# A change to a kernel

A Trainium2 kernel in Tile. Each change is traced through the code before it is run; then its result is given, and at the end why.

## The kernel

This version passes the check below.

~~~python
from contextlib import ExitStack
import concourse.bass as bass
import concourse.tile as tile
from concourse import mybir
from concourse.masks import make_identity
from concourse._compat import with_exitstack
F32 = mybir.dt.float32
I32 = mybir.dt.int32
AF = mybir.ActivationFunctionType
ALU = mybir.AluOpType
AX = mybir.AxisListType
@with_exitstack
def recurrent_moe_kernel(
    ctx: ExitStack,
    tc: tile.TileContext,
    x: bass.AP,
    W_in: bass.AP,
    b_in: bass.AP,
    W_g: bass.AP,
    b_g: bass.AP,
    W_out: bass.AP,
    b_out: bass.AP,
    wg: bass.AP,
    w1: bass.AP,
    w2: bass.AP,
    w3: bass.AP,
    sw1: bass.AP,
    sw2: bass.AP,
    sw3: bass.AP,
    out: bass.AP,
):
    nc = tc.nc
    P = 128
    B, S, D = x.shape
    N = B * S
    SD = W_g.shape[1]
    E = wg.shape[0]
    H = w1.shape[2]
    K = 4
    G = 8
    EG = E // G
    LG = 4
    EPS = 1e-5
    CAP = max(1, int(1.25 * N * K / E))
    SLOTS = E * CAP
    NJ = N // P
    CT = 4
    CW = CT * P
    NC = N // CW
    RT = 8
    NR = NJ // RT
    KD = D // P
    KH = H // P
    XR = D + E + 1
    TR = RT * P
    EJ = CAP // P
    EP = CAP + P
    FIRST = 2 * P
    FM = 72
    FS, FG = 32, 64
    BIG = 1.0e30
    GONE = -3.0e38
    x_f = x.rearrange("b s d -> (b s) d")
    out_f = out.rearrange("b s d -> (b s) d")
    PSUM = bass.MemoryType.PSUM
    dram = ctx.enter_context(tc.tile_pool(name="dram", bufs=1, space=bass.MemoryType.DRAM))
    keep = ctx.enter_context(tc.tile_pool(name="keep", bufs=1))
    wpool = ctx.enter_context(tc.tile_pool(name="wpool", bufs=2))
    ps_tp = ctx.enter_context(tc.tile_pool(name="ps_tp", bufs=2, space=PSUM))
    ps_mm = ctx.enter_context(tc.tile_pool(name="ps_mm", bufs=4, space=PSUM))
    ps_o = ctx.enter_context(tc.tile_pool(name="ps_o", bufs=2, space=PSUM))
    xd_d = dram.tile([FIRST + E * EP, XR], F32, name="xd_d")
    y_d = dram.tile([N + CAP, D], F32, name="y_d")
    ident = keep.tile([P, P], F32, name="ident")
    make_identity(nc, ident)
    used = keep.tile([P, E, EJ], I32, name="used")
    start = keep.tile([1, E, EJ], I32, name="start")
    last = keep.tile([1, 2, E], I32, name="last")
    dump = keep.tile([P, EJ], F32, name="dump")
    s_all = keep.tile([P, NJ, D], F32, name="s_all")
    def mm(ps, pairs):
        for i, (lhsT, rhs) in enumerate(pairs):
            nc.tensor.matmul(ps, lhsT, rhs, start=(i == 0), stop=(i == len(pairs) - 1))
    def apart(key, ins):
        tc.declare_no_dep(ins.ins, group=key, reason="different rows")
        tc.add_to_no_dep_group(key, ins.ins)
    def chunk(rows, c):
        r, h = divmod(c, RT // CT)
        return rows[r * TR : (r + 1) * TR, :].rearrange("(p j) d -> p j d", j=RT)[:, h * CT : (h + 1) * CT, :]
    def load_expert(e):
        w = wpool.tile([P, 3, KD, H], F32, tag="w", name=f"w_{e}")
        for i, src in enumerate((w1, w3, w2)):
            nc.sync.dma_start(out=w[:, i], in_=src[e].rearrange("(k p) h -> p k h", p=P))
        return w
    def glu_hidden(pool, w_a, w_b, xT, n, name):
        hT = pool.tile([P, KH, CW], F32, tag="hT", name=f"hT_{name}")
        for m in range(KH):
            cols = slice(m * P, (m + 1) * P)
            pa = ps_mm.tile([P, CW], F32, tag="mm", name=f"pa_{name}_{m}")
            mm(pa[:, :n], [(w_a[:, k, cols], xT[:, k, :n]) for k in range(KD)])
            pb = ps_mm.tile([P, CW], F32, tag="mm", name=f"pb_{name}_{m}")
            mm(pb[:, :n], [(w_b[:, k, cols], xT[:, k, :n]) for k in range(KD)])
            a = pool.tile([P, CW], F32, tag="silu", name=f"a_{name}_{m}")
            nc.scalar.activation(a[:, :n], pa[:, :n], AF.Silu)
            nc.vector.tensor_tensor(hT[:, m, :n], a[:, :n], pb[:, :n], ALU.mult)
        return hT
    def transpose_in(src, j, p0, p1):
        for k, ps in enumerate((p0, p1)):
            nc.tensor.transpose(ps[:, j * P : (j + 1) * P], src[:, k * P : (k + 1) * P], ident)
    ET = mybir.EngineType
    engines = {ET.PE, ET.DVE, ET.Activation, ET.SP}
    with tc.tile_pool(name="ab", bufs=1) as ab, tc.tile_pool(name="xp", bufs=4) as xp, tc.tile_pool(
        name="rt", bufs=2
    ) as rt, tc.tile_pool(name="sh", bufs=2) as sh, tc.manual_schedule(engines=engines):
        xts, stats, xnT, states = {}, {}, {}, {}
        def load_x(r):
            xt = xp.tile([P, RT, XR], F32, tag="xt", name=f"xt_{r}")
            rows = x_f[r * TR : (r + 1) * TR, :].rearrange("(p j) d -> p j d", j=RT)
            for h in range(0, RT, CT):
                nc.sync.dma_start(out=xt[:, h : h + CT, 0:D], in_=rows[:, h : h + CT, :])
            xts[r] = xt
        load_x(0)
        wg_n = ab.tile([E, D], F32, name="wg_n")
        nc.scalar.dma_start(out=wg_n, in_=wg)
        Win = sh.tile([P, KH, CW], F32, tag="hT", name="Win")[:, :, 0 : D + SD]
        nc.scalar.dma_start(out=Win, in_=W_in.rearrange("(k p) c -> p k c", p=P))
        Wg_e = ab.tile([P, KD, SD], F32, name="Wg_e")
        nc.scalar.dma_start(out=Wg_e, in_=W_g[0:D, :].rearrange("(k p) c -> p k c", p=P))
        Wg_s = ab.tile([SD, SD], F32, name="Wg_s")
        nc.scalar.dma_start(out=Wg_s, in_=W_g[D : D + SD, :])
        bin_e = ab.tile([P, KD], F32, name="bin_e")
        bin_s = ab.tile([SD, 1], F32, name="bin_s")
        fb = ab.tile([P, 1], F32, name="fb")
        with nc.allow_non_contiguous_dma(reason="a bias, once"):
            nc.scalar.dma_start(out=bin_e, in_=b_in[0:D].rearrange("(k p) -> p k", p=P))
            nc.scalar.dma_start(out=bin_s, in_=b_in[D : D + SD].rearrange("(p o) -> p o", o=1))
            nc.scalar.dma_start(out=fb[FS : FS + SD, :], in_=b_in[D : D + SD].rearrange("(p o) -> p o", o=1))
            nc.scalar.dma_start(out=fb[FG : FG + SD, :], in_=b_g.rearrange("(p o) -> p o", o=1))
        load_x(1)
        sw = ab.tile([P, 3, KD, H], F32, name="sw")
        for i, src in enumerate((sw1, sw3, sw2)):
            nc.sync.dma_start(out=sw[:, i], in_=src.rearrange("(k p) h -> p k h", p=P))
        Wo_e = sh.tile([P, CT, D], F32, tag="zt", name="Wo_e")[:, 0:KD, :]
        nc.scalar.dma_start(out=Wo_e, in_=W_out[0:D, :].rearrange("(k p) c -> p k c", p=P))
        bo = ab.tile([1, D], F32, name="bo")
        nc.scalar.dma_start(out=bo, in_=b_out.rearrange("(o d) -> o d", o=1))
        Wo_s = ab.tile([SD + 1, D], F32, name="Wo_s")
        nc.scalar.dma_start(out=Wo_s[0:SD, :], in_=W_out[D : D + SD, :])
        nhalf = ab.tile([P, RT], F32, name="nhalf")
        nc.vector.memset(nhalf, -0.5)
        ones = ab.tile([P, P], F32, name="ones")
        nc.vector.memset(ones, 1.0)
        tri = ab.tile([P, P], F32, name="tri")
        nc.vector.memset(tri, 1.0)
        nc.gpsimd.affine_select(
            out=tri, in_=tri, compare_op=ALU.is_gt, fill=0.0, base=0, pattern=[[1, P]], channel_multiplier=-1
        )
        eoff = ab.tile([P, E], F32, name="eoff")
        nc.gpsimd.iota(eoff, [[EP, E]], base=FIRST + CAP, channel_multiplier=0, allow_small_or_imprecise_dtypes=True)
        tok_f = ab.tile([P, NR, RT], F32, name="tok_f")
        nc.gpsimd.iota(
            tok_f, [[TR, NR], [1, RT]], base=0, channel_multiplier=RT, allow_small_or_imprecise_dtypes=True
        )
        at = ab.tile([P, EJ], F32, name="at")
        nc.gpsimd.iota(at, [[P, EJ]], base=0, channel_multiplier=1, allow_small_or_imprecise_dtypes=True)
        nc.vector.tensor_scalar(dump, at, float(N), None, ALU.add)
        ahead = ab.tile([1, E, EJ], F32, name="ahead")
        nc.gpsimd.iota(ahead, [[EP, E], [P, EJ]], base=P, channel_multiplier=0, allow_small_or_imprecise_dtypes=True)
        smask = ab.tile([P, E, RT], F32, name="smask")
        nc.vector.memset(smask, 1.0)
        nc.vector.memset(smask[:, :, 0:1], 0.0)
        hole = ab.tile([P, XR], F32, name="hole")
        nc.vector.memset(hole, 0.0)
        nc.scalar.dma_start(
            out=y_d[N : N + CAP, :].rearrange("(i p) d -> p i d", p=P),
            in_=hole[:, 0:D].unsqueeze(1).to_broadcast([P, EJ, D]),
        )
        nc.scalar.dma_start(out=xd_d[FIRST - P : FIRST, :], in_=hole)
        Gts, Sis = [], []
        for i in range(2):
            Gts.append(ab.tile([SD, TR], F32, name=f"Gt_{i}"))
            Sis.append(ab.tile([SD + 1, TR], F32, name=f"Si_{i}"))
            nc.gpsimd.memset(Sis[i], 1.0)
        Wf = ab.tile([P, KD, FM], F32, name="Wf")
        Wio = ab.tile([P, KD, D], F32, name="Wio")
        WiT = sh.tile([P, CT, D], F32, tag="zt", name="WiT")[:, 0:KD, :]
        WiTs = ab.tile([SD, D], F32, name="WiTs")
        def feature_weights():
            nc.vector.memset(Wf, 0.0)
            pw = ps_tp.tile([P, CW], F32, tag="tp", name="pw")
            for k in range(KD):
                nc.tensor.transpose(pw[:, k * E : (k + 1) * E], wg_n[:, k * P : (k + 1) * P], ident[:E, :E])
            nc.vector.tensor_copy(Wf[:, :, 0:E], pw[:, : KD * E].rearrange("p (k e) -> p k e", k=KD))
            nc.vector.tensor_copy(Wf[:, :, FS : FS + SD], Win[:, :, D : D + SD])
            for m in range(KD):
                pi = ps_tp.tile([P, CW], F32, tag="tp", name=f"pi_{m}")
                for k in range(KD):
                    nc.tensor.transpose(pi[:, k * P : (k + 1) * P], Win[:, k, m * P : (m + 1) * P], ident)
                nc.vector.tensor_copy(WiT[:, m, :], pi[:, 0:D])
            pi = ps_tp.tile([P, CW], F32, tag="tp", name="pi_s")
            for k in range(KD):
                nc.tensor.transpose(pi[:SD, k * P : (k + 1) * P], Win[:, k, D : D + SD], ident)
            nc.vector.tensor_copy(WiTs, pi[:SD, 0:D])
            for k in range(KD):
                ds = slice(k * P, (k + 1) * P)
                pg = ps_o.tile([P, 2, D], F32, tag="o", name=f"pwg_{k}")
                mm(
                    pg[:, 0, 0:SD],
                    [(WiT[:, m, ds], Wg_e[:, m, :]) for m in range(KD)] + [(WiTs[:, ds], Wg_s)],
                )
                nc.vector.tensor_copy(Wf[:, k, FG : FG + SD], pg[:, 0, 0:SD])
            pb_ = ps_o.tile([P, 2, D], F32, tag="o", name="pgb")
            mm(
                pb_[FG : FG + SD, 0, 0:1],
                [(Wg_e[:, m, :], bin_e[:, m : m + 1]) for m in range(KD)] + [(Wg_s, bin_s)],
            )
            nc.vector.tensor_scalar(
                fb[FG : FG + SD, :], pb_[FG : FG + SD, 0, 0:1], fb[FG : FG + SD, :], 0.5, ALU.add, ALU.mult
            )
        def out_weights():
            for k in range(KD):
                ds = slice(k * P, (k + 1) * P)
                pg = ps_o.tile([P, 2, D], F32, tag="o", name=f"pwo_{k}")
                mm(pg[:, 0, :], [(WiT[:, m, ds], Wo_e[:, m, :]) for m in range(KD)])
                nc.vector.tensor_copy(Wio[:, k, :], pg[:, 0, :])
            pb_ = ps_o.tile([P, 2, D], F32, tag="o", name="pob")
            mm(pb_[0:1, 0, :], [(bin_e[:, m : m + 1], Wo_e[:, m, :]) for m in range(KD)])
            nc.vector.tensor_tensor(bo, bo, pb_[0:1, 0, :], ALU.add)
            nc.scalar.dma_start(out=Wo_s[SD : SD + 1, :], in_=bo)
        def scale(r):
            xt = xts[r]
            st6 = xp.tile([P, RT, 6], F32, tag="st6", name=f"st6_{r}")
            mv = xp.tile([P, RT, 2], F32, tag="mv", name=f"mv_{r}")
            for j in range(RT):
                nc.vector.bn_stats(st6[:, j, :], xt[:, j, 0:D])
                nc.vector.bn_aggr(mv[:, j, :], st6[:, j, :])
            rstd = xp.tile([P, RT], F32, tag="rstd", name=f"rstd_{r}")
            nc.vector.tensor_scalar(rstd, mv[:, :, 1], EPS, None, ALU.add)
            nc.gpsimd.tensor_tensor(rstd, rstd, nhalf, ALU.pow)
            stats[r] = mv, rstd
        def norm(r):
            xt = xts[r]
            mv, rstd = stats.pop(r)
            for j in range(RT):
                nc.vector.tensor_scalar(
                    xt[:, j, 0:D], xt[:, j, 0:D], mv[:, j, 0:1], rstd[:, j : j + 1], ALU.subtract, ALU.mult
                )
        def to_features(r, h):
            xt = xts[r]
            xT = xnT[r, h] = xp.tile([P, KD, CW], F32, tag="xnT", name=f"xnT_{r}_{h}")
            p0 = ps_tp.tile([P, CW], F32, tag="tp", name=f"xp0_{r}_{h}")
            p1 = ps_tp.tile([P, CW], F32, tag="tp", name=f"xp1_{r}_{h}")
            for j in range(CT):
                transpose_in(xt[:, h * CT + j, 0:D], j, p0, p1)
            nc.scalar.copy(xT[:, 0, :], p0)
            nc.vector.tensor_copy(xT[:, 1, :], p1)
        def features(r, h):
            xT = xnT[r, h]
            pf = ps_mm.tile([P, CW], F32, tag="mm", name=f"pf_{r}_{h}")
            mm(pf[:FM, :], [(Wf[:, k, :], xT[:, k, :]) for k in range(KD)])
            lT = sh.tile([E, CW], F32, tag="lT", name=f"lT_{r}_{h}")
            nc.scalar.copy(lT, pf[0:E, :])
            def by_time(t):
                return t[0:SD, :].rearrange("s (p j) -> s j p", j=RT)[:, h * CT : (h + 1) * CT, :]
            nc.scalar.activation(
                by_time(Sis[r % 2]),
                pf[FS : FS + SD, :].rearrange("s (j p) -> s j p", j=CT),
                AF.Identity,
                bias=fb[FS : FS + SD, :],
            )
            nc.scalar.activation(
                by_time(Gts[r % 2]),
                pf[FG : FG + SD, :].rearrange("s (j p) -> s j p", j=CT),
                AF.Tanh,
                bias=fb[FG : FG + SD, :],
                scale=0.5,
            )
            return lT
        def logits(lg, lT, h):
            for j in range(CT):
                nc.tensor.transpose(lg[:, h * CT + j, :], lT[:, j * P : (j + 1) * P], ident[:E, :E])
        def recur(r):
            g, s = Gts[r % 2], Sis[r % 2][0:SD, :]
            nc.vector.tensor_scalar(g, g, 0.5, 0.5, ALU.mult, ALU.add)
            nc.vector.scalar_tensor_tensor(s, g, 1.0, s, ALU.subtract, ALU.mult)
            first = (r * TR) % S == 0
            before = 0.0 if first else Sis[(r - 1) % 2][0:SD, TR - 1 : TR]
            nc.vector.tensor_tensor_scan(s, g, s, before, ALU.mult, ALU.subtract)
        def project(r, j):
            st = Sis[r % 2][0 : SD + 1, :].rearrange("s (p j) -> s j p", j=RT)
            po = ps_o.tile([P, 2, D], F32, tag="o", name=f"po_{r}_{j}")
            for i in range(2):
                h, jj = divmod(j + i, CT)
                tk = slice(jj * P, (jj + 1) * P)
                mm(
                    po[:, i, :],
                    [(xnT[r, h][:, k, tk], Wio[:, k, :]) for k in range(KD)] + [(st[:, j + i, :], Wo_s)],
                )
            nc.scalar.copy(s_all[:, r * RT + j : r * RT + j + 2, :], po)
        wide = [P, RT, E]
        def choose(r, lg):
            xt = xts[r]
            gs = rt.tile([P, RT, G], F32, tag="gs", name=f"gs_{r}")
            nc.vector.tensor_reduce(gs, lg.rearrange("p j (g i) -> p j g i", g=G), AX.X, ALU.max)
            g8 = rt.tile([P, RT, 8], F32, tag="g8", name=f"g8_{r}")
            for j in range(RT):
                nc.vector.max(g8[:, j, :], gs[:, j, :])
            nc.vector.memset(g8[:, :, LG:8], -GONE)
            gb = rt.tile([P, RT, G], F32, tag="gb", name=f"gb_{r}")
            for j in range(RT):
                nc.vector.match_replace(gb[:, j, :], g8[:, j, :], gs[:, j, :], GONE)
            nc.vector.tensor_scalar(gb, gb, GONE, -BIG, ALU.is_gt, ALU.mult)
            ml = rt.tile(wide, F32, tag="ml", name=f"ml_{r}")
            nc.vector.tensor_tensor(
                ml.rearrange("p j (g i) -> p j g i", g=G),
                lg.rearrange("p j (g i) -> p j g i", g=G),
                gb.unsqueeze(3).to_broadcast([P, RT, G, EG]),
                ALU.add,
            )
            v8 = rt.tile([P, RT, 8], F32, tag="v8", name=f"v8_{r}")
            for j in range(RT):
                nc.vector.max(v8[:, j, :], ml[:, j, :])
            ex = rt.tile(wide, F32, tag="ex", name=f"ex_{r}")
            nc.vector.tensor_tensor(ex, lg, v8[:, :, 0:1].to_broadcast(wide), ALU.subtract)
            nc.scalar.activation(ex, ex, AF.Exp)
            nc.vector.memset(v8[:, :, K:8], -GONE)
            mr = rt.tile(wide, F32, tag="sl", name=f"mr_{r}")
            for j in range(RT):
                nc.vector.match_replace(mr[:, j, :], v8[:, j, :], ml[:, j, :], GONE)
            M = rt.tile([P, E, RT], F32, tag="M", name=f"M_{r}")
            nc.vector.tensor_scalar(M.rearrange("p e j -> p j e"), mr, GONE, None, ALU.is_equal)
            cum = rt.tile([P, E, RT], F32, tag="cum", name=f"cum_{r}")
            nc.vector.tensor_tensor_scan(
                cum.rearrange("p e j -> p (e j)"),
                smask.rearrange("p e j -> p (e j)"),
                M.rearrange("p e j -> p (e j)"),
                0.0,
                ALU.mult,
                ALU.add,
            )
            Z = rt.tile([P, RT], F32, tag="Z", name=f"Z_{r}")
            nc.vector.tensor_reduce(Z, ex, AX.X, ALU.add)
            nc.vector.tensor_tensor(ex, ex, M.rearrange("p e j -> p j e"), ALU.mult)
            z4 = rt.tile([P, RT], F32, tag="z4", name=f"z4_{r}")
            nc.vector.tensor_reduce(z4, ex, AX.X, ALU.add)
            nc.vector.scalar_tensor_tensor(z4, Z, 1e-9, z4, ALU.mult, ALU.add)
            nc.vector.reciprocal(z4, z4)
            nc.vector.tensor_tensor(
                xt[:, :, D : D + E], ex, z4.unsqueeze(2).to_broadcast(wide), ALU.mult
            )
            nc.vector.tensor_copy(xt[:, :, XR - 1], tok_f[:, r, :])
            return M, cum
        def count(r, cum):
            pc = ps_mm.tile([P, 2, E], F32, tag="mm", name=f"pc_{r}")
            nc.tensor.matmul(pc[:, 0, :], ones, cum[:, :, RT - 1], start=True, stop=True)
            nc.tensor.matmul(pc[:, 1, :], tri, cum[:, :, RT - 1], start=True, stop=True)
            return pc
        carry = ab.tile([P, E], F32, name="carry")
        nc.vector.memset(carry, -(CAP + 1.0))
        def place(r, M, cum, pc):
            base = rt.tile([P, E], F32, tag="base", name=f"base_{r}")
            nc.vector.tensor_tensor(base, pc[:, 1, :], carry, ALU.add)
            nc.vector.tensor_tensor(carry, pc[:, 0, :], carry, ALU.add)
            ejs = [P, E, RT]
            pos = rt.tile(ejs, F32, tag="pos", name=f"pos_{r}")
            nc.vector.tensor_tensor(pos, cum, base.unsqueeze(2).to_broadcast(ejs), ALU.add)
            nc.vector.scalar_tensor_tensor(M, pos, 0.0, M, ALU.is_lt, ALU.mult)
            nc.vector.tensor_tensor(pos, pos, eoff.unsqueeze(2).to_broadcast(ejs), ALU.add)
            sl = rt.tile(wide, F32, tag="sl", name=f"sl_{r}")
            nc.vector.tensor_tensor(sl.rearrange("p j e -> p e j"), pos, M, ALU.mult)
            t8 = rt.tile([P, RT, 8], F32, tag="t8", name=f"t8_{r}")
            for j in range(RT):
                nc.vector.max(t8[:, j, :], sl[:, j, :])
            put = rt.tile([P, RT, K], I32, tag="put", name=f"put_{r}")
            nc.vector.tensor_scalar(put, t8[:, :, 0:K], at[:, 0:1], None, ALU.max)
            return put
        def send(index, rows):
            apart(
                "xd",
                nc.gpsimd.indirect_dma_start(
                    out=xd_d,
                    out_offset=bass.IndirectOffsetOnAxis(ap=index, axis=0),
                    in_=rows,
                    in_offset=None,
                ),
            )
        def fill(e0, e1):
            for e in range(e0, e1):
                row0 = nc.sync.value_load(last[0:1, 1, e : e + 1], min_val=FIRST, max_val=FIRST + E * EP - P)
                apart("xd", nc.sync.dma_start(out=xd_d[bass.ds(row0, P), :], in_=hole))
        def ends():
            n = rt.tile([P, E], F32, tag="base", name="tokens")
            nc.vector.tensor_scalar(n, carry, CAP + 1.0, float(CAP), ALU.add, ALU.min)
            nc.vector.tensor_scalar(last[:, 0, :], n[0:1, :], float(CAP - 2 * P), None, ALU.is_gt)
            nc.vector.scalar_tensor_tensor(last[:, 1, :], n[0:1, :], -float(CAP), eoff[0:1, :], ALU.add, ALU.add)
            eje = [P, E, EJ]
            nc.vector.tensor_tensor(
                used, at.unsqueeze(1).to_broadcast(eje), n.unsqueeze(2).to_broadcast(eje), ALU.is_lt
            )
            any_f = sh.tile([P, CW], F32, tag="silu", name="any_f")[0:1, 0 : E * EJ].rearrange(
                "p (e j) -> p e j", e=E
            )
            nc.vector.tensor_tensor(
                any_f,
                at[0:1, :].unsqueeze(1).to_broadcast([1, E, EJ]),
                n[0:1, :].unsqueeze(2).to_broadcast([1, E, EJ]),
                ALU.is_lt,
            )
            nc.vector.tensor_tensor(any_f, any_f, ahead, ALU.mult)
            nc.vector.tensor_scalar(start, any_f, float(FIRST - P), None, ALU.add)
        def dispatch(r, put, j0, j1):
            for j in range(j0, j1):
                for k in range(K):
                    send(put[:, j, k : k + 1], xts[r][:, j, :])
        def shared_out(c, hT):
            zt = sh.tile([P, CT, D], F32, tag="zt", name=f"zt_{c}")
            for j in range(0, CT, 2):
                pz = ps_o.tile([P, 2, D], F32, tag="o", name=f"pz_{c}_{j}")
                for i in range(2):
                    tk = slice((j + i) * P, (j + i + 1) * P)
                    mm(pz[:, i, :], [(hT[:, m, tk], sw[:, 2, m, :]) for m in range(KH)])
                nc.scalar.copy(zt[:, j : j + 2, :], pz)
            nc.sync.dma_start(out=chunk(y_d, c), in_=zt)
        scale(0)
        feature_weights()
        norm(0)
        late = None
        for r in range(NR + 1):
            new, old = r < NR, r > 0
            c = 2 * (r - 1)
            if r + 2 < NR:
                load_x(r + 2)
            if new:
                to_features(r, 0)
            if old:
                project(r - 1, 0)
            if late is not None:
                shared_out(c - 1, late)
            if r == NR:
                fill(2 * E // 4, 3 * E // 4)
            if new:
                l0 = features(r, 0)
                to_features(r, 1)
            if old:
                project(r - 1, 2)
            if new:
                l1 = features(r, 1)
                lg = ps_tp.tile([P, RT, E], F32, tag="tp", name=f"lg_{r}")
                logits(lg, l0, 0)
                logits(lg, l1, 1)
                if r == 0:
                    scale(1)
                M, cum = choose(r, lg)
            if r == 0:
                out_weights()
            if old:
                hT = glu_hidden(sh, sw[:, 0], sw[:, 1], xnT[r - 1, 0], CW, f"s{c}")
                project(r - 1, 4)
                project(r - 1, 6)
            if new:
                pc = count(r, cum)
                put = place(r, M, cum, pc)
                dispatch(r, put, 0, RT // 2)
                if r + 1 == NR:
                    ends()
                    fill(0, E // 4)
                recur(r)
            if r + 1 < NR:
                norm(r + 1)
            if old:
                shared_out(c, hT)
                if r + 1 >= NR:
                    q = 2 * (r + 1 - NR) + 1
                    fill(q * E // 4, (q + 1) * E // 4)
                late = glu_hidden(sh, sw[:, 0], sw[:, 1], xnT[r - 1, 1], CW, f"s{c + 1}")
            if r + 2 < NR:
                scale(r + 2)
            if new:
                dispatch(r, put, RT // 2, RT)
        shared_out(NC - 1, late)
        first_w = load_expert(0)
    spans = [(i, min(CW, CAP - i)) for i in range(0, CAP, CW)]
    LAST = len(spans) - 1
    NX = NC - 3
    with tc.tile_pool(name="fin", bufs=NX, reuse_waits="tile") as fin, tc.manual_schedule(
        engines=engines
    ), ExitStack() as stack:
        mp = stack.enter_context(tc.tile_pool(name="moe", bufs=2, reuse_waits="tile"))
        ws, xes, rows, xTs, hTs = {0: first_w}, {}, {}, {}, {}
        def load_slots(e, i):
            s0, n = spans[i]
            xe = xes[e, i] = mp.tile(
                [P, n // P, XR], F32, tag=f"xe{n}", bufs=4 if n == CW else 2, name=f"xe_{e}_{s0}"
            )
            for j in range(n // P):
                q = s0 // P + j
                row0 = nc.sync.value_load(start[0:1, e, q : q + 1], min_val=FIRST - P, max_val=FIRST + E * EP - P)
                nc.sync.dma_start(out=xe[:, j, :], in_=xd_d[bass.ds(row0, P), :])
        def turn(e, i):
            s0, n = spans[i]
            m, j0 = n // P, s0 // P
            xe = xes[e, i]
            p0 = ps_tp.tile([P, CW], F32, tag="tp", name=f"ep0_{e}_{s0}")
            p1 = ps_tp.tile([P, CW], F32, tag="tp", name=f"ep1_{e}_{s0}")
            for j in range(m):
                transpose_in(xe[:, j, :], j, p0, p1)
            xT = xTs[e, i] = mp.tile([P, KD, n], F32, tag=f"xT{n}", name=f"xT_{e}_{s0}")
            nc.vector.tensor_copy(xT[:, 0, :n], p0[:, :n])
            nc.vector.tensor_copy(xT[:, 1, :n], p1[:, :n])
            row_f = mp.tile([P, CT], F32, tag="row_f", name=f"rf_{e}_{s0}")
            nc.vector.tensor_copy(row_f[:, :m], dump[:, j0 : j0 + m])
            nc.vector.copy_predicated(row_f[:, :m], used[:, e, j0 : j0 + m], xe[:, :m, XR - 1])
            row = rows[e, i] = mp.tile([P, CT], I32, tag="row", bufs=4, name=f"row_{e}_{s0}")
            nc.vector.tensor_copy(row[:, :m], row_f[:, :m])
        def hidden(e, i):
            hTs[e, i] = glu_hidden(mp, ws[e][:, 0], ws[e][:, 1], xTs.pop((e, i)), spans[i][1], f"{e}_{i}")
        def expert_out(e, i):
            s0, n = spans[i]
            w, xe, row, hT = ws[e], xes.pop((e, i)), rows.pop((e, i)), hTs.pop((e, i))
            ob = mp.tile([P, CT, D], F32, tag="ob", bufs=3, name=f"ob_{e}_{s0}")
            for j0 in range(0, n // P, 2):
                if n == CW:
                    po = ps_o.tile([P, 2, D], F32, tag="o", name=f"eo_{e}_{s0}_{j0}")
                    pos = [po[:, i, :] for i in range(2)]
                    order = [(m, i) for i in range(2) for m in range(KH)]
                else:
                    pos = [
                        ps_o.tile([P, 2, D], F32, tag="o", name=f"eo_{e}_{s0}_{j0 + i}")[:, 0, :] for i in range(2)
                    ]
                    order = [(m, i) for m in range(KH) for i in range(2)]
                for m, i in order:
                    tk = slice((j0 + i) * P, (j0 + i + 1) * P)
                    nc.tensor.matmul(pos[i], hT[:, m, tk], w[:, 2, m, :], start=(m == 0), stop=(m == KH - 1))
                for i in range(2):
                    j = j0 + i
                    nc.scalar.activation(ob[:, j, :], pos[i], AF.Copy, scale=xe[:, j, D + e : D + e + 1])
                    apart(
                        f"y{e}",
                        nc.gpsimd.indirect_dma_start(
                            out=y_d,
                            out_offset=bass.IndirectOffsetOnAxis(ap=row[:, j : j + 1], axis=0),
                            in_=ob[:, j, :],
                            in_offset=None,
                            compute_op=ALU.add,
                        ),
                    )
        def last_span(e):
            if (e, LAST) in xes:
                _, (more,) = nc.values_load_multi_w_load_instructions(
                    last[0:1, 0, e : e + 1], engines=(ET.PE, ET.DVE, ET.Activation, ET.Pool), min_val=0, max_val=1
                )
                with tc.If(more > 0):
                    hidden(e, LAST)
                    expert_out(e, LAST)
        xr = [None] * NC
        def load_residual(c, pool):
            xr[c] = pool.tile([P, CT, D], F32, tag="xr", name=f"xr_{c}")
            nc.sync.dma_start(out=xr[c], in_=chunk(x_f, c))
        for i in range(LAST + 1):
            load_slots(0, i)
        for e in range(E + 1):
            new, old = e < E, e > 0
            if new:
                turn(e, 0)
            if old:
                hidden(e - 1, 1)
                expert_out(e - 1, 0)
            if e + 1 < E:
                load_slots(e + 1, 0)
            if old:
                last_span(e - 1)
            if new:
                turn(e, 1)
                hidden(e, 0)
                turn(e, LAST)
            if old:
                expert_out(e - 1, 1)
            if e + 1 < E:
                ws[e + 1] = load_expert(e + 1)
                for i in range(1, LAST + 1):
                    load_slots(e + 1, i)
            if e % 2 == 1 and e // 2 < NX:
                load_residual(e // 2, fin)
        stack.close()
        tail = stack.enter_context(tc.tile_pool(name="tail", bufs=NC - NX, reuse_waits="tile"))
        for c in range(NX, NC):
            load_residual(c, tail)
        ys = []
        for c in range(NC):
            ys.append(tail.tile([P, CT, D], F32, tag="y", bufs=NC, name=f"y_{c}"))
            nc.sync.dma_start(out=ys[c], in_=chunk(y_d, c))
        for c, y in enumerate(ys):
            nc.scalar.activation(y, y, AF.Silu)
            nc.vector.tensor_tensor(y, y, s_all[:, c * CT : (c + 1) * CT, :], ALU.mult)
            nc.vector.tensor_tensor(xr[c], xr[c], y, ALU.add)
            nc.sync.dma_start(out=chunk(out_f, c), in_=xr[c])
_INS = [
    "L0_attn_x",
    "L0_attn_W_in",
    "L0_attn_b_in",
    "L0_attn_W_g",
    "L0_attn_b_g",
    "L0_attn_W_out",
    "L0_attn_b_out",
    "L0_ffn_wg",
    "L0_ffn_w1",
    "L0_ffn_w2",
    "L0_ffn_w3",
    "L0_ffn_sw1",
    "L0_ffn_sw2",
    "L0_ffn_sw3",
]
def kernel(**inputs):
    import numpy as _np
    import concourse.bacc as _bacc
    import concourse.tile as _tile
    from concourse import mybir as _mybir
    from concourse.bass_utils import run_bass_kernel_spmd as _run
    nc = _bacc.Bacc("TRN2", target_bir_lowering=False, num_devices=1)
    arrays, args = {}, []
    for name in _INS:
        a = _np.ascontiguousarray(inputs[name])
        arrays[f"in_{name}_dram"] = a
        args.append(nc.dram_tensor(f"in_{name}_dram", a.shape, _mybir.dt.from_np(a.dtype), kind="ExternalInput").ap())
    shape = inputs["L0_attn_x"].shape
    args.append(nc.dram_tensor("out_0_dram", shape, _mybir.dt.float32, kind="ExternalOutput").ap())
    with _tile.TileContext(nc) as tc:
        recurrent_moe_kernel(tc, *args)
    r = _run(nc, [arrays], core_ids=[0])
    return r.results[0]["out_0_dram"]
~~~

## The check

Each version is built for the chip and then run in the instruction-level simulator with its race detector on. The run must end, and the outputs must be finite and agree with the reference within bounds. A version can fail by a data race, a semaphore race, a deadlock, NaN or inf, wrong values, a read of memory that it has not written, or a refusal by the build. The simulator fills memory that was never written with NaN and refuses most reads of bytes that still belong to an earlier tile. Tile gives a tile its slot at its first write; tiles of one tag take their slots in the order in which the code first writes them, while other ready work may be reordered; a deadlock over slots is found when the kernel is built. The race detector takes semaphore waits and drains, with what follows from them, as order. Queue order serves between TensorE's matmuls and transposes, except in the row-tile case below; on another engine it does not order a compute instruction's write after an earlier compute instruction's read, whatever the distance. It also counts as data races, when nothing orders them, two engines on one PSUM bank and 32-partition quadrant, reads included; two matmuls from different row tiles of one tiling mode into one bank and quadrant; and two Pool instructions in which different Q7 cores both read or both write the same 16 partitions, the cores being counted from each operand's start partition. A wait on an engine's compute instruction covers its earlier compute instructions. Most reads of SBUF or PSUM bytes last written under another tensor's name are refused, padding included.

## Change 1, to the kernel above

~~~diff
--- before.py
+++ after.py
@@ -6,6 +6,7 @@
 from concourse._compat import with_exitstack
 F32 = mybir.dt.float32
 I32 = mybir.dt.int32
+U16 = mybir.dt.uint16
 AF = mybir.ActivationFunctionType
 ALU = mybir.AluOpType
 AX = mybir.AxisListType
@@ -51,7 +52,8 @@
     NR = NJ // RT
     KD = D // P
     KH = H // P
-    XR = D + E + 1
+    XU = D + E + 1
+    XR = 320
     TR = RT * P
     EJ = CAP // P
     EP = CAP + P
@@ -100,7 +102,7 @@
             mm(pa[:, :n], [(w_a[:, k, cols], xT[:, k, :n]) for k in range(KD)])
             pb = ps_mm.tile([P, CW], F32, tag="mm", name=f"pb_{name}_{m}")
             mm(pb[:, :n], [(w_b[:, k, cols], xT[:, k, :n]) for k in range(KD)])
-            a = pool.tile([P, CW], F32, tag="silu", name=f"a_{name}_{m}")
+            a = pool.tile([P, CW], F32, tag="silu", bufs=3, name=f"a_{name}_{m}")
             nc.scalar.activation(a[:, :n], pa[:, :n], AF.Silu)
             nc.vector.tensor_tensor(hT[:, m, :n], a[:, :n], pb[:, :n], ALU.mult)
         return hT
@@ -110,14 +112,16 @@
     ET = mybir.EngineType
     engines = {ET.PE, ET.DVE, ET.Activation, ET.SP}
     with tc.tile_pool(name="ab", bufs=1) as ab, tc.tile_pool(name="xp", bufs=4) as xp, tc.tile_pool(
+        name="pl", bufs=2
+    ) as plp, tc.tile_pool(
         name="rt", bufs=2
     ) as rt, tc.tile_pool(name="sh", bufs=2) as sh, tc.manual_schedule(engines=engines):
-        xts, stats, xnT, states = {}, {}, {}, {}
+        xts, stats, xnT, pls = {}, {}, {}, {}
         def load_x(r):
-            xt = xp.tile([P, RT, XR], F32, tag="xt", name=f"xt_{r}")
+            xt = xp.tile([P, RT, D], F32, tag="xt", bufs=3, name=f"xt_{r}")
             rows = x_f[r * TR : (r + 1) * TR, :].rearrange("(p j) d -> p j d", j=RT)
             for h in range(0, RT, CT):
-                nc.sync.dma_start(out=xt[:, h : h + CT, 0:D], in_=rows[:, h : h + CT, :])
+                nc.sync.dma_start(out=xt[:, h : h + CT, :], in_=rows[:, h : h + CT, :])
             xts[r] = xt
         load_x(0)
         wg_n = ab.tile([E, D], F32, name="wg_n")
@@ -176,9 +180,9 @@
             in_=hole[:, 0:D].unsqueeze(1).to_broadcast([P, EJ, D]),
         )
         nc.scalar.dma_start(out=xd_d[FIRST - P : FIRST, :], in_=hole)
-        Gts, Sis = [], []
+        Gt = ab.tile([SD, TR], F32, name="Gt")
+        Sis = []
         for i in range(2):
-            Gts.append(ab.tile([SD, TR], F32, name=f"Gt_{i}"))
             Sis.append(ab.tile([SD + 1, TR], F32, name=f"Si_{i}"))
             nc.gpsimd.memset(Sis[i], 1.0)
         Wf = ab.tile([P, KD, FM], F32, name="Wf")
@@ -232,7 +236,7 @@
             st6 = xp.tile([P, RT, 6], F32, tag="st6", name=f"st6_{r}")
             mv = xp.tile([P, RT, 2], F32, tag="mv", name=f"mv_{r}")
             for j in range(RT):
-                nc.vector.bn_stats(st6[:, j, :], xt[:, j, 0:D])
+                nc.vector.bn_stats(st6[:, j, :], xt[:, j, :])
                 nc.vector.bn_aggr(mv[:, j, :], st6[:, j, :])
             rstd = xp.tile([P, RT], F32, tag="rstd", name=f"rstd_{r}")
             nc.vector.tensor_scalar(rstd, mv[:, :, 1], EPS, None, ALU.add)
@@ -243,7 +247,14 @@
             mv, rstd = stats.pop(r)
             for j in range(RT):
                 nc.vector.tensor_scalar(
-                    xt[:, j, 0:D], xt[:, j, 0:D], mv[:, j, 0:1], rstd[:, j : j + 1], ALU.subtract, ALU.mult
+                    xt[:, j, :], xt[:, j, :], mv[:, j, 0:1], rstd[:, j : j + 1], ALU.subtract, ALU.mult
+                )
+        def halves(r):
+            pl = pls[r] = plp.tile([P, RT, XR], F32, tag="pl", name=f"pl_{r}")
+            for h in range(0, RT, CT):
+                nc.vector.tensor_copy(
+                    pl[:, h : h + CT, 0:D].bitcast(U16).rearrange("p j (t d) -> p j t d", t=2),
+                    xts[r][:, h : h + CT, :].bitcast(U16).rearrange("p j (d t) -> p j t d", t=2),
                 )
         def to_features(r, h):
             xt = xts[r]
@@ -251,14 +262,14 @@
             p0 = ps_tp.tile([P, CW], F32, tag="tp", name=f"xp0_{r}_{h}")
             p1 = ps_tp.tile([P, CW], F32, tag="tp", name=f"xp1_{r}_{h}")
             for j in range(CT):
-                transpose_in(xt[:, h * CT + j, 0:D], j, p0, p1)
+                transpose_in(xt[:, h * CT + j, :], j, p0, p1)
             nc.scalar.copy(xT[:, 0, :], p0)
             nc.vector.tensor_copy(xT[:, 1, :], p1)
         def features(r, h):
             xT = xnT[r, h]
             pf = ps_mm.tile([P, CW], F32, tag="mm", name=f"pf_{r}_{h}")
             mm(pf[:FM, :], [(Wf[:, k, :], xT[:, k, :]) for k in range(KD)])
-            lT = sh.tile([E, CW], F32, tag="lT", name=f"lT_{r}_{h}")
+            lT = sh.tile([P, CW], F32, tag="silu", bufs=3, name=f"lT_{r}_{h}")[0:E, :]
             nc.scalar.copy(lT, pf[0:E, :])
             def by_time(t):
                 return t[0:SD, :].rearrange("s (p j) -> s j p", j=RT)[:, h * CT : (h + 1) * CT, :]
@@ -269,7 +280,7 @@
                 bias=fb[FS : FS + SD, :],
             )
             nc.scalar.activation(
-                by_time(Gts[r % 2]),
+                by_time(Gt),
                 pf[FG : FG + SD, :].rearrange("s (j p) -> s j p", j=CT),
                 AF.Tanh,
                 bias=fb[FG : FG + SD, :],
@@ -280,7 +291,7 @@
             for j in range(CT):
                 nc.tensor.transpose(lg[:, h * CT + j, :], lT[:, j * P : (j + 1) * P], ident[:E, :E])
         def recur(r):
-            g, s = Gts[r % 2], Sis[r % 2][0:SD, :]
+            g, s = Gt, Sis[r % 2][0:SD, :]
             nc.vector.tensor_scalar(g, g, 0.5, 0.5, ALU.mult, ALU.add)
             nc.vector.scalar_tensor_tensor(s, g, 1.0, s, ALU.subtract, ALU.mult)
             first = (r * TR) % S == 0
@@ -299,7 +310,7 @@
             nc.scalar.copy(s_all[:, r * RT + j : r * RT + j + 2, :], po)
         wide = [P, RT, E]
         def choose(r, lg):
-            xt = xts[r]
+            pl = pls[r]
             gs = rt.tile([P, RT, G], F32, tag="gs", name=f"gs_{r}")
             nc.vector.tensor_reduce(gs, lg.rearrange("p j (g i) -> p j g i", g=G), AX.X, ALU.max)
             g8 = rt.tile([P, RT, 8], F32, tag="g8", name=f"g8_{r}")
@@ -346,9 +357,10 @@
             nc.vector.scalar_tensor_tensor(z4, Z, 1e-9, z4, ALU.mult, ALU.add)
             nc.vector.reciprocal(z4, z4)
             nc.vector.tensor_tensor(
-                xt[:, :, D : D + E], ex, z4.unsqueeze(2).to_broadcast(wide), ALU.mult
-            )
-            nc.vector.tensor_copy(xt[:, :, XR - 1], tok_f[:, r, :])
+                pl[:, :, D : D + E], ex, z4.unsqueeze(2).to_broadcast(wide), ALU.mult
+            )
+            nc.vector.tensor_copy(pl[:, :, XU - 1], tok_f[:, r, :])
+            nc.vector.memset(pl[:, :, XU:XR], 0.0)
             return M, cum
         def count(r, cum):
             pc = ps_mm.tile([P, 2, E], F32, tag="mm", name=f"pc_{r}")
@@ -397,7 +409,7 @@
             nc.vector.tensor_tensor(
                 used, at.unsqueeze(1).to_broadcast(eje), n.unsqueeze(2).to_broadcast(eje), ALU.is_lt
             )
-            any_f = sh.tile([P, CW], F32, tag="silu", name="any_f")[0:1, 0 : E * EJ].rearrange(
+            any_f = sh.tile([P, CW], F32, tag="silu", bufs=3, name="any_f")[0:1, 0 : E * EJ].rearrange(
                 "p (e j) -> p e j", e=E
             )
             nc.vector.tensor_tensor(
@@ -411,7 +423,7 @@
         def dispatch(r, put, j0, j1):
             for j in range(j0, j1):
                 for k in range(K):
-                    send(put[:, j, k : k + 1], xts[r][:, j, :])
+                    send(put[:, j, k : k + 1], pls[r][:, j, :])
         def shared_out(c, hT):
             zt = sh.tile([P, CT, D], F32, tag="zt", name=f"zt_{c}")
             for j in range(0, CT, 2):
@@ -424,6 +436,7 @@
         scale(0)
         feature_weights()
         norm(0)
+        halves(0)
         late = None
         for r in range(NR + 1):
             new, old = r < NR, r > 0
@@ -467,6 +480,7 @@
                 recur(r)
             if r + 1 < NR:
                 norm(r + 1)
+                halves(r + 1)
             if old:
                 shared_out(c, hT)
                 if r + 1 >= NR:
@@ -486,30 +500,33 @@
         engines=engines
     ), ExitStack() as stack:
         mp = stack.enter_context(tc.tile_pool(name="moe", bufs=2, reuse_waits="tile"))
-        ws, xes, rows, xTs, hTs = {0: first_w}, {}, {}, {}, {}
+        ws, xqs, xes, rows, xTs, hTs = {0: first_w}, {}, {}, {}, {}, {}
         def load_slots(e, i):
             s0, n = spans[i]
+            xq = xqs[e, i] = mp.tile([P, 2 * KD, n], U16, tag=f"xq{n}", bufs=4 if n == CW else 2, name=f"xq_{e}_{s0}")
             xe = xes[e, i] = mp.tile(
-                [P, n // P, XR], F32, tag=f"xe{n}", bufs=4 if n == CW else 2, name=f"xe_{e}_{s0}"
+                [P, n // P, XU - D], F32, tag=f"xe{n}", bufs=4 if n == CW else 2, name=f"xe_{e}_{s0}"
             )
             for j in range(n // P):
                 q = s0 // P + j
                 row0 = nc.sync.value_load(start[0:1, e, q : q + 1], min_val=FIRST - P, max_val=FIRST + E * EP - P)
-                nc.sync.dma_start(out=xe[:, j, :], in_=xd_d[bass.ds(row0, P), :])
+                nc.sync.dma_start_transpose(
+                    out=xq[:, :, j * P : (j + 1) * P], in_=xd_d.bitcast(U16)[bass.ds(row0, P), 0 : 2 * D]
+                )
+                nc.sync.dma_start(out=xe[:, j, :], in_=xd_d[bass.ds(row0, P), D:XU])
         def turn(e, i):
             s0, n = spans[i]
             m, j0 = n // P, s0 // P
-            xe = xes[e, i]
-            p0 = ps_tp.tile([P, CW], F32, tag="tp", name=f"ep0_{e}_{s0}")
-            p1 = ps_tp.tile([P, CW], F32, tag="tp", name=f"ep1_{e}_{s0}")
-            for j in range(m):
-                transpose_in(xe[:, j, :], j, p0, p1)
+            xe, xq = xes[e, i], xqs.pop((e, i))
             xT = xTs[e, i] = mp.tile([P, KD, n], F32, tag=f"xT{n}", name=f"xT_{e}_{s0}")
-            nc.vector.tensor_copy(xT[:, 0, :n], p0[:, :n])
-            nc.vector.tensor_copy(xT[:, 1, :n], p1[:, :n])
+            for k in range(KD):
+                nc.vector.tensor_copy(
+                    xT[:, k, :].bitcast(U16).rearrange("p (n t) -> p n t", t=2),
+                    xq.rearrange("p (t k) n -> p k n t", t=2)[:, k],
+                )
             row_f = mp.tile([P, CT], F32, tag="row_f", name=f"rf_{e}_{s0}")
             nc.vector.tensor_copy(row_f[:, :m], dump[:, j0 : j0 + m])
-            nc.vector.copy_predicated(row_f[:, :m], used[:, e, j0 : j0 + m], xe[:, :m, XR - 1])
+            nc.vector.copy_predicated(row_f[:, :m], used[:, e, j0 : j0 + m], xe[:, :m, E])
             row = rows[e, i] = mp.tile([P, CT], I32, tag="row", bufs=4, name=f"row_{e}_{s0}")
             nc.vector.tensor_copy(row[:, :m], row_f[:, :m])
         def hidden(e, i):
@@ -533,7 +550,7 @@
                     nc.tensor.matmul(pos[i], hT[:, m, tk], w[:, 2, m, :], start=(m == 0), stop=(m == KH - 1))
                 for i in range(2):
                     j = j0 + i
-                    nc.scalar.activation(ob[:, j, :], pos[i], AF.Copy, scale=xe[:, j, D + e : D + e + 1])
+                    nc.scalar.activation(ob[:, j, :], pos[i], AF.Copy, scale=xe[:, j, e : e + 1])
                     apart(
                         f"y{e}",
                         nc.gpsimd.indirect_dma_start(
~~~

### Trace

1. The hunks in order.
- `U16` is added; `XU = D + E + 1`, `XR = 320`, which widens `xd_d` and `hole`.
- Tag `silu` gets `bufs=3` in `glu_hidden` (pools `sh` and `mp`).
- New pool `plp` (`bufs=2`); `xt` becomes `[P, RT, D]` with `bufs=3`.
- One `Gt` replaces `Gts[0]` and `Gts[1]`.
- `scale`, `norm`, `to_features` read the whole `xt` row.
- New `halves(r)` writes `pl[:, :, 0:D]` as 16-bit planes.
- `lT` moves to tag `silu`; `any_f` gets `bufs=3`.
- `choose` writes gates, token index and padding into `pl`; `dispatch` sends `pl`.
- `halves(0)` and `halves(r + 1)` follow `norm`.
- `load_slots` gains `xq` and `dma_start_transpose` on `nc.sync`; `xe` shrinks to `XU - D` columns.
- `turn` swaps TensorE transposes for VectorE copies; gate and token columns are re-indexed.

2. Sizes. `transpose_in` fills two tiles `p0, p1`, so `KD = 2` and `D = 256`. `FS = 32` bounds `E` at 32, and `XR = 320` needs `XU <= 320`. With `E = 32`, `XU = 289`. `Win` and `Wo_e` fit their tags with `KH = 2`. `N` is not printed. `turn(e, 1)` and `turn(e, LAST)` each pop `xqs`, so `LAST` must be at least 2. Three spans ending in a span of `2 * P` give `CAP = 1280 = 1.25 * N * 4 / 32`, so `N = 8192`, `NJ = 64`, `NR = 8`, `NC = 16`, `EJ = 10`. Spans are (0, 512), (512, 512), (1024, 256), and each key is popped once.

3. Does the plane layout round-trip? In `halves`, output element `(t, d)` sits at `t*256 + d` and input at `d*2 + t`: low halves in columns 0..255, high halves in 256..511. The transpose reads `xd_d.bitcast(U16)[rows, 0:512]`, 128 by 512, into `xq[:, 0:4, j*128:(j+1)*128]`. With column `c*128 + p` landing at `xq[p, c]`, `c = t*2 + k`. `"p (t k) n -> p k n t"` with `t=2` decodes that, and `xT[p, k, n]` gets halves `t` of feature `k*128 + p`. How the builder folds 512 columns into a 3-D output is not in the printed lines. The copies are uint16 to uint16; values below 65536 stay exact in an fp32 datapath.

4. Can a token row now look like NaN as fp32? Word `w` of `pl[:, j, 0:128]` holds two low mantissa halves. Its exponent bits come from an arbitrary 16-bit value, so about 1 word in 256 has an all-ones exponent. Who reads these columns as F32? Only `send`, an F32-to-F32 `indirect_dma_start` without `compute_op`, so there is neither cast nor arithmetic. Engines read them only through `U16` views, and `xe` loads `D:XU`. No such word reaches `out`. Whether the simulator inspects bytes moved by a DMA for finiteness, the Trainium skill does not say.

5. Is all of `pl` written before `send` reads `pls[r][:, j, :]`? `halves` covers 0..255, the gate product 256..287, `tensor_copy(pl[:, :, XU - 1], ...)` column 288, and `memset(pl[:, :, XU:XR], 0.0)` 289..319. All 320 columns are written under `pl_r` before `dispatch(r, put, 0, 4)`. `hole` is memset over its 320 columns, so filled rows are whole as well. In `xe`, column `e` is source column `256 + e`, and column `E = 32` is source 288, the token index; both new indices match.

6. Slots of `pl`, two buffers. `pl_0` precedes the loop; trip 0 writes `pl_1` in the second slot. Trip 1 calls `halves(2)`, which needs the release of `pl_0`. Its last reader is `dispatch(0, put, 4, 8)` at the end of trip 0, on GpSimd, which needs only `put_0` and `pl_0`. Trip 6 writes `pl_7` after `pl_5`, last read in trip 5. Every wait points back in code order.

7. Slots of `xt`, three buffers. Trip 0 loads `xt_2` into the third slot. Trip 1 loads `xt_3`, needing `xt_0`, whose last readers are now `halves(0)` and `to_features(0, 1)`, both done by trip 0. Trip 5 loads `xt_7` after `xt_4`, last read in trip 4. `dispatch` no longer holds `xt`.

8. Is the single `Gt` overwritten early? `features(r, 0)` and `features(r, 1)` write its two halves on ScalarE, and `recur(r)` reads and rewrites it on VectorE later in the same trip. `features(r + 1, 0)` comes after `recur(r)` in code, and Tile tracks that write-after-read on the one tile. The scan's carry is `Sis[(r - 1) % 2][0:SD, TR - 1 : TR]`, not a gate value, so nothing of the previous `Gt` is wanted.

9. Tag `silu` in `sh`. A middle trip first-writes `lT_r_0`, `lT_r_1`, `a_0`, `a_1`, `a_0`, `a_1`. Both `lT` tiles stay live until `logits`; two earlier `a` tiles of the prior trip were already consumed by their `tensor_tensor`. `a_1` reuses the slot of `lT_r_0` after `logits(lg, l0, 0)`. In trip 7 `any_f` (320 of 512 columns) takes a slot whose holder finished earlier. `lT` is written and read only at `[0:E, :]`.

10. Space, first phase, per partition. `xt` was 4 × 9248 = 36992 bytes; now 3 × 8192 + 2 × 10240 = 45056, up 8064. One `Gt` saves 4096. `lT` frees 4096 and `silu` gains 2048. `hole` gains 124. Net growth is about 2044 bytes, small. Second phase: `xe` was 4 × 4624 + 2 × 2312 = 23120; now `xq` takes 4 × 4096 + 2 × 2048 = 20480, `xe` 4 × 528 + 2 × 264 = 2640 before padding, and `silu` adds 2048. Growth is again about 2 KiB.

11. Is the transpose legal? The Trainium skill, DMA: Bandwidth & Descriptors, asks for an HWDGE issuer, an SBUF destination, a 2-byte dtype (it names bf16 and fp16), partitions a multiple of 16 and 32-byte alignment. Issuer is `nc.sync`, destination offsets are `j * 256` bytes, 128 partitions, element size 2. It also warns of two transposing streams; all transposes here come from SP, one stream. The source row offset is register-held, and `row0` now feeds two DMAs; whether the builder takes `bass.ds` and uint16 on a transpose is not printed.

12. Order of the `xd_d` reads. The transposes read rows through a view of the same `xd_d` tile, in the same place as the plain load of `D:XU`, after every `send` and `fill` in code. Rows read come from `start`: used blocks hold tokens plus one `fill` block of 128 rows, and unused blocks point at `FIRST - P`, written from `hole`. Every row read has columns 0..288 written.

13. Slots of `xq` and removed waits. For `xq512`: (0,0), (0,1), (1,0), (1,1) fill four slots; (2,0) in trip 1 waits on (0,0), released by `turn(0, 0)`. For `xq256`: (e+1, 2) waits on (e−1, 2), released by `turn(e - 1, LAST)` outside the `If`. The removed transposes take `ps_tp` waits with them; `xT` is now ordered after the DMA by its read of `xq`, and the matmuls by their read of `xT`.

14. Weighing. No step reached a certain fault. The possible ones, in order of meeting: a build refusal of the uint16 transpose with a dynamic offset or of the 2 KiB growth, then NaN-shaped words in the scatter of step 4, then the fold of step 3. The riskiest new access is the transposed read of `xd_d`; in token rows `halves` fills the columns it reads, and the `(t k)` rearrange restores the words. The forecast is a pass, with moderate confidence.

Verdict before the run: it passes the check (chance of passing: 60 in 100).

### Result

The version produced NaN or inf.

~~~text
NonfiniteError: pl_0_228 has 61 nan elements, 0.14892578125%
~~~

## Trying a fix

Step 4 found this fault and left its outcome open. In `pl_0`, 61 elements at 0.14892578125% means 40960 elements, 128 by `XR = 320`: one `pls[r][:, j, :]` read by `send` as F32. A repair must type both sides of that copy as integers; `send` alone covers every dispatch.

~~~diff
--- before.py
+++ after.py
@@ -391,7 +391,7 @@
                 "xd",
                 nc.gpsimd.indirect_dma_start(
-                    out=xd_d,
+                    out=xd_d.bitcast(I32),
                     out_offset=bass.IndirectOffsetOnAxis(ap=index, axis=0),
-                    in_=rows,
+                    in_=rows.bitcast(I32),
                     in_offset=None,
                 ),
~~~

Both views are I32 of the same element size, so the scatter copies 320 words a row with no cast, and no float reading of the planes remains; `xe` reads only true floats. Sizes and slots stay as built. Open risks are whether the indirect DMA takes a bitcast destination, and the untested fold of 512 transposed columns into `xq`, which the first fault may have hidden. A pass is likely. Chance of passing: 80 in 100.

The patched version passed the check.

The run confirms that an integer-typed scatter passes, and it accepts the bitcast destination and the fold into `xq`; it was not run on a chip. The moved bytes, the order and the overlap are as before, so the patch quiets the check by typing the copy as what it carries, and gives up nothing. `pl` and `xd_d` stay declared `F32`, so a later float read of columns 0..127 would fail likewise. The message does not name its reader; `send` follows from the code.

## Why change 1 failed

The deciding rule is read from the message and the run together: a float-typed operand that a DMA reads is checked for NaN, even when only moved. In the passing kernel `send` read `xts[r][:, j, :]`, which held real finite floats. The Trainium skill, DMA: Bandwidth & Descriptors, describes an ordinary DMA as a memory copy and calls one whose source and destination dtypes differ a cast; here both sides are `F32`, so likely only the checker objects (not run on a chip).

The trace in hindsight. Step 4 found the words and their reader, then left the rule open. It weighed only casts, arithmetic and `out`, but the check lists "NaN or inf" among the ways to fail without limiting it to the outputs, and `plp.tile([P, RT, XR], F32, tag="pl", ...)` shows that the operand is float-typed. A count per `send`, 128 × 128 / 256 = 64 words with an all-ones exponent, makes NaN patterns near certain on every schedule.

Step 14 listed these words among the possible faults, yet called the transposed read of `xd_d` "the riskiest new access", when the plain scatter in `send` was the one that failed. The build accepted the uint16 transpose with `bass.ds`, and the patched version keeps it and the fold of step 3, so neither was a fault in the simulator. The slot and space counts of steps 6, 7, 10 and 13 recount correctly.

To carry over. When a change packs raw 16-bit halves into a tile declared as float, list every instruction that reads it under the float dtype, plain DMAs included, and count the expected NaN patterns per operand. In this case a mere copy of such words failed the check, and an integer dtype passed.
